# A change to a kernel

A Trainium2 kernel in raw Bass. Each change is traced through the code before it is run; then its result is given, and at the end why.

## The inputs

The reference program's inputs, by name, type and shape:

~~~text
L0_attn_hidden_states: float32 [16, 256, 128]
L0_attn_Wq: float32 [128, 128]
L0_attn_bq: float32 [128]
L0_attn_Wk: float32 [128, 128]
L0_attn_bk: float32 [128]
L0_attn_Wv: float32 [128, 128]
L0_attn_bv: float32 [128]
L0_attn_Wfq: float32 [128, 128]
L0_attn_bfq: float32 [128]
L0_attn_Wfk: float32 [128, 128]
L0_attn_bfk: float32 [128]
L0_ffn_norm_scale: float32 [128]
L0_ffn_gate_w: float32 [32, 128]
L0_ffn_gate_b: float32 [32]
L0_ffn_w1: float32 [32, 256, 128]
L0_ffn_b1: float32 [32, 256]
L0_ffn_w2: float32 [32, 128, 128]
L0_ffn_b2: float32 [32, 128]
~~~

## The kernel

This version passes the check below. Parts that the changes do not touch are left out, as marked.

~~~python
from contextlib import ExitStack
import concourse.bass as bass
from concourse import mybir
P = 128
H = 128
NTOK = 4096
NTILE = NTOK // P
NCHUNK = 2
CT = NTILE // NCHUNK
NE = 32
TOPK = 4
PAIRS = CT * TOPK
GT = 4
EW = 3 * H
ST = -(-(CT * TOPK + NE - 1) // (2 * GT)) * 2 * GT
NG = ST // GT
GW = GT * H
SLOTS = ST * P
NB = CT // 2
NHEAD = 16
HD = H // NHEAD
# ... lines 22 to 28 left out
NGF = NCHUNK * NG
# ... lines 30 to 43 left out
def sweep(eng, lead, n, tail, body, cut=None, late=None, steps=2):
    for k in range(lead):
        body(k, k % 2, k // 2)
    for first, stop, run in ((lead, cut or n, body), (cut or n, n, late)):
        if first < stop:
            assert (stop - first) % steps == 0 and first % 2 == 0
            with eng.Fori(0, (stop - first) // steps) as i:
                for j in range(steps):
                    run(i * steps + (first + j), j % 2, i * (steps // 2) + (first + j) // 2)
    for k in range(n, n + tail):
        (late or body)(k, k % 2, k // 2)
def live(k, lag, n):
    return not isinstance(k, int) or 0 <= k - lag < n
def wait_count(eng, sem, count):
    if not isinstance(count, int) or count > 0:
        eng.wait_ge(sem, count)
def build(nc, x, wq, bq, wk, bk, wvT, bv, wfqT, bfq, wfkT, bfk,
          nscale, gwT, gate_b, w12T, b1, b2, out, xs, ys):
    with ExitStack() as ctx:
        def sb(name, shape, dt=F32):
            return ctx.enter_context(nc.sbuf_tensor(name, shape, dt))
        def sem(name):
            return ctx.enter_context(nc.semaphore(name))
        X = sb("X", [P, NTILE * H])
        U = sb("U", [P, NTILE * H])
        W = sb("W", [P, NE * EW])
        YG = sb("YG", [P, PAIRS, H])
        xrow = sb("xrow", [P, 2, GW])
# ... lines 72 to 78 stand in the diff
        ident = sb("ident", [P, P])
        centre = sb("centre", [P, P])
        overH = sb("overH", [3, P], BF16)
        before = sb("before", [P, P], BF16)
        ones = sb("ones", [P, P], BF16)
        parts_on = sb("parts_on", [96, P], BF16)
        expert_no = sb("expert_no", [P, NE], BF16)
        slot_no = sb("slot_no", [NE, ST])
        steps128 = sb("steps128", [NE, CT])
# ... lines 88 to 122 left out
        chosen = sb("chosen", [P, NCHUNK * PAIRS * NE], BF16)
        place = sb("place", [P, PAIRS * NE])
        mask = sb("mask", [P, CT * NE], BF16)
        pairsum = sb("pairsum", [P, GT * 2 * NE], BF16)
        tsum = sb("tsum", [P, NRG * NE], BF16)
        counts = sb("counts", [NE, 1])
        over = sb("over", [NE, CT])
        ntiles = sb("ntiles", [NE, 1], BF16)
        span = sb("span", [NE, 1])
# ... lines 132 to 138 stand in the diff
        row = sb("row", [P, NCHUNK * PAIRS], I32)
        dlog = sb("dlog", [P, PAIRS])
        elog = sb("elog", [P, PAIRS])
        esum = sb("esum", [P, CT])
        erec = sb("erec", [P, CT])
        wtop = sb("wtop", [P, NCHUNK * PAIRS])
# ... lines 145 to 151 stand in the diff
        kvd = sb("kvd", [P, 2, KVW])
# ... lines 153 to 159 stand in the diff
        HT = PS[:, 6, :]
        YP = PS[:, 7, :]
        LOG = [PS[:, 2, 0:GT * NE], PS[:, 5, 0:GT * NE]]
        RANK = PS[:, 3, :]
        CNT = PS[0:NE, 4, 0:1]
# ... lines 165 to 170 stand in the diff
        x_rest_loaded = sem("x_rest_loaded")
        router_loaded = sem("router_loaded")
        b_loaded = sem("b_loaded")
        attn_loaded = sem("attn_loaded")
        w_loaded = sem("w_loaded")
        zero_ready = sem("zero_ready")
        filled = [sem(f"filled{c}") for c in range(NCHUNK)]
        const_step = sem("const_step")
        chain = sem("chain")
# ... lines 180 to 187 left out
        weighted = sem("weighted")
# ... lines 189 to 196 left out
        topi_done = sem("topi_done")
# ... lines 198 to 200 left out
        tsum_ready = sem("tsum_ready")
# ... lines 202 to 206 left out
        rows_ready = sem("rows_ready")
        route_done = sem("route_done")
# ... lines 209 to 213 left out
        glu_ready = sem("glu_ready")
        lin_ready = sem("lin_ready")
        swish_ready = sem("swish_ready")
        hid_ready = sem("hid_ready")
# ... lines 218 to 221 left out
        combined = sem("combined")
# ... lines 223 to 227 left out
        w_ready = sem("w_ready")
# ... lines 229 to 241 left out
        attn_done = sem("attn_done")
# ... lines 243 to 248 left out
        zero = YG[:, 0:PAIRS // 2, :].rearrange("p a h -> p (a h)")
        ZW = PAIRS // 2 * H
# ... lines 251 to 254 left out
        def w1_pair(k):
            return W[:, bass.ds(k * (2 * EW), 2 * EW)].rearrange("p (e n) -> p e n", n=EW)[:, :, 0:2 * H]
        block = ctx.enter_context(nc.Block())
        @block.sync
        def _(sp):
            for g in range(NRG):
                t = slice(g * GT, (g + 1) * GT)
                sp.dma_start(X[:, g * GW:(g + 1) * GW].rearrange("p (t h) -> p t h", h=H), x_v[0][:, t])\
# ... lines 263 to 291 left out
            def experts(f):
                def load(c, k, r):
                    t0 = f * (NGF + 3) + c * NG
                    wait_count(sp, turned, k + (t0 - 4 if c == 0 and isinstance(k, int) and k < 2 else t0 - 1))
                    sp.dma_start(xrow[:, r, :], xs_v[c][bass.ds(k, 1)].rearrange("g p n -> (g p) n"))\
                        .then_inc(xrow_loaded[r], 16)
                def store(c, k, r):
                    sp.wait_ge(yrow_ready, k + (f * NGF + c * NG + 1))
# ... lines 300 to 302 left out
                for c in range(NCHUNK):
                    sp.wait_ge(scattered[c], 16 * PAIRS * (f + 1))
# ... lines 305 to 318 left out
            for c in range(NCHUNK):
                for g in range(NCG):
                    sp.wait_ge(b2_added, NCHUNK + c + 1)
                    sp.wait_ge(combined, PAIRS * (NCHUNK + c) + CG * TOPK * (g + 1))
# ... lines 323 to 327 left out
        def _(pool):
# ... lines 329 to 342 left out
            step(g.iota(expert_no[:], [[1, NE]], base=0, channel_multiplier=0, allow_small_or_imprecise_dtypes=True))
# ... lines 344 to 354 left out
            hb = headblock[:].rearrange("p (b d) -> p b d", d=HD)
            step(g.affine_select(out=hb, in_=hb, compare_op=ALU.is_ge, fill=0.0,
                                 base=0, pattern=[[-HD, NHEAD], [0, HD]], channel_multiplier=1))
            step(g.affine_select(out=headcol[:], in_=headcol[:], compare_op=ALU.is_ge, fill=0.0,
                                 base=0, pattern=[[-HD, NHEAD]], channel_multiplier=1))
            pool.wait_ge(const_step, made[0])
            step(g.affine_select(out=hb, in_=hb, compare_op=ALU.is_ge, fill=0.0,
                                 base=HD - 1, pattern=[[HD, NHEAD], [0, HD]], channel_multiplier=-1))
            step(g.affine_select(out=headcol[:], in_=headcol[:], compare_op=ALU.is_ge, fill=0.0,
                                 base=HD - 1, pattern=[[HD, NHEAD]], channel_multiplier=-1))
            assert made[0] == NCONST
            g.memset(YG[:, 0:PAIRS // 2, :], 0.0).then_inc(zero_ready, 1)
            def keep_to_experts(f, c, i):
                k, part = divmod((36 * i + (2750 if c else -50)) // 10, 10)
                if k < 1:
                    return
                if part >= 7 and k < NGF:
                    pool.wait_ge(xT_ready, f * NGF + k + 1)
                elif part >= 5 and k >= 3:
                    pool.wait_ge(hidT_ready, f * NGF + k - 2)
                elif part >= 2:
                    pool.wait_ge(turned, f * (NGF + 3) + k + 1)
                elif k > 1:
                    pool.wait_ge(multiplied, f * (NGF + 2) + k - 1)
            def keep_to_front(i):
                if 20 <= i < 32 and (i - 20) % 3 == 0:
                    pool.wait_ge(mask_ready, NRG + (i - 20) // 3 + 1)
                elif 36 <= i < 36 + NE // 2:
                    pool.wait_ge(w_ready, i - 35)
# ... lines 384 to 389 left out
            def keep_to_attention(c, i):
                ph = NCHUNK + c
                k, part = divmod((i - 9 - 2 * c) * 355 // 100, 10)
                if 0 <= k <= NB + 1 and part < 4:
# ... lines 394 to 402 left out
            def scatter(ph):
# ... lines 404 to 406 left out
                pool.wait_ge(rows_ready, CT * ph + GT)
                if ph < NCHUNK:
                    pool.wait_ge(filled[c], 16 * NZ)
                for t in range(CT):
                    if t and t % GT == 0:
                        pool.wait_ge(rows_ready, CT * ph + t + GT)
                    for k in range(TOPK):
# ... lines 414 to 419 left out
                        i = c * PAIRS + t * TOPK + k
# ... lines 421 to 424 left out
            def gather(ph):
# ... lines 426 to 431 left out
                for t in range(CT):
                    if ph and t % CG == 0:
                        pool.wait_ge(combined, PAIRS * (ph - 1) + TOPK * (t + CG))
                    wait_count(pool, gathered[t % 2], 16 * TOPK * ((ph * CT + t) // 2))
                    for k in range(TOPK):
# ... lines 437 to 440 left out
                        i = c * PAIRS + t * TOPK + k
                        pool.indirect_dma_start(
                            out=YG[:, t * TOPK + k, :], out_offset=None,
# ... lines 444 to 451 left out
        def _(act):
# ... lines 453 to 456 left out
            def route(ph, n):
# ... lines 458 to 460 left out
                if ph >= NCHUNK:
                    act.wait_ge(scattered[c], 16 * PAIRS * (ph // NCHUNK))
                def rows(first, stop):
                    for t in SCALAR_TILES[first:stop]:
# ... lines 465 to 470 left out
                for q in range(NRG):
# ... lines 472 to 474 left out
                    a.activation(tT[:, q % 2, :], TP[q % 2], ACT.Copy, scale=scale_col[:, 0:1]).then_inc(tT_done, 1)
# ... lines 476 to 478 left out
                for t in range(CT):
                    xt = X[:, (c * CT + t) * H:(c * CT + t + 1) * H]
# ... lines 481 to 484 left out
                    a.activation(xt, xt, ACT.Identity, scale=bscale[:, t:t + 1], bias=bshift[:, t:t + 1])\
                        .then_inc(base_done, 1)
                act.wait_ge(dlog_ready, ph + 1)
                a.activation(elog[:], dlog[:], ACT.Exp).then_inc(elog_ready, 1)
            def experts(f):
                g0, t0, m0 = f * NGF, f * (NGF + 3), f * (NGF + 2)
                def step(k, r, m):
                    s = 1 - r
                    if live(k, 4, NGF):
                        act.wait_ge(multiplied, k + (m0 - 1))
                        wait_count(act, yrow_stored[r], (m + (g0 // 2 - 2)) * 16)
# ... lines 496 to 503 stand in the diff
                        a.activation(hidT[:, s, :], HT, ACT.Copy).then_inc(hidT_ready, 1)
                    if live(k, 0, NGF):
                        act.wait_ge(turned, k + (t0 + 1))
                        wait_count(act, multiplied, k + (m0 - 1))
                        a.activation(xT[:, r, :], TP[r], ACT.Copy, bias=1.0).then_inc(xT_ready, 1)
                sweep(act, 8, NGF, 4, step, steps=4)
            def attention(c, n):
                n0, a0, b0 = c * NB, c * (NB + 2), c * (NB + 1)
                normalise(n)
                act.wait_ge(norm_ready, n + 1)
                def norm_rows(k, s):
                    wait_count(act, qkv_turned, k + (a0 - 1))
# ... lines 516 to 519 left out
                def step(k, r, m):
                    s = 1 - r
                    if live(k, -1, NB):
                        norm_rows(k + 1, s)
                    if live(k, 0, NB):
                        act.wait_ge(qkv_turned, k + (a0 + 1))
                        a.activation(aT[:, r, :], PS[:, 0, 0:2 * H], ACT.Copy).then_inc(aT_ready, 1)
                    if live(k, 2, NB):
                        act.wait_ge(qkv_turned, k + (a0 + 1))
                        wait_count(act, ctx_kv_done, k + (b0 - 2))
                        a.activation(qT[:, r, :], PS[:, 1, 0:2 * H], ACT.Copy).then_inc(qT_ready, 1)
                    if live(k, 1, NB):
                        act.wait_ge(nmax_ready, k + n0)
                        wait_count(act, ctx_kv_done, k + (b0 - 2))
                        for i in range(4):
                            a.activation(esm[:, s, i, :], PS[:, 2 + 2 * s + i // 2, (i % 2) * H:(i % 2 + 1) * H], ACT.Exp,
                                         bias=nmax[:, s, i:i + 1], accum_out=ssum[:, s, i:i + 1]).then_inc(esm_ready, 1)
                    if c == 0 and live(k, 1, NB):
                        act.wait_ge(srec_ready, k + n0)
                        for i in range(2):
                            a.activation(vext[:, s, i, 0:H], PS[:, 2 + 2 * s + i, 2 * H:3 * H], ACT.Copy,
                                         scale=vext[:, s, i, H:H + 1]).then_inc(v_copied, 1)
                norm_rows(0, 0)
                sweep(act, 4, NB - 2, 5, step)
            for c in range(NCHUNK):
# ... lines 545 to 551 stand in the diff
                    act.wait_ge(b2_turned, f * NCHUNK + c + 1)
                    for i in range(2):
                        a.activation(weightsT[c][i], PS[:, 2 * i:2 * i + 2, :].rearrange("p b n -> p (b n)"), ACT.Copy)\
                            .then_inc(b2_copied, 1)
            add_b2(0)
            experts(0)
            for c in range(NCHUNK):
                attention(c, NCHUNK + 2 * c)
                route(NCHUNK + c, NCHUNK + 2 * c + 1)
# ... lines 561 to 563 left out
        def _(dve):
            v = nc.vector
            linked = [0]
            def link(ins):
                linked[0] += 1
                ins.then_inc(chain, 1)
                dve.wait_ge(chain, linked[0])
            def stats(t, c):
                v.bn_stats(st[:, bass.ds(t * 6, 6)], X[:, bass.ds(t * H, H)]).then_inc(stats_done[c], 1)
            def normalise(c, done, n, rows):
# ... lines 574 to 576 left out
                v.tensor_tensor(sum2[:], s6[:, 1, :], s6[:, 4, :], ALU.add).then_inc(chain, 1)
                v.tensor_tensor(dif[:], s6[:, 1, :], s6[:, 4, :], ALU.subtract).then_inc(chain, 1)
                link(v.tensor_tensor(var[:], s6[:, 2, :], s6[:, 5, :], ALU.add))
                link(v.scalar_tensor_tensor(dif[:], dif[:], 0.25, dif[:], ALU.mult, ALU.mult))
                link(v.scalar_tensor_tensor(var[:], var[:], 1.0 / H, dif[:], ALU.mult, ALU.add))
                link(v.tensor_scalar(vq[:, 0:CT], var[:], EPS, None, ALU.add))
                v.scalar_tensor_tensor(vq[:, CT:2 * CT], vq[:, 0:CT], EPS, var[:], ALU.mult, ALU.add)\
                    .then_inc(var_ready, 1)
                dve.wait_ge(std_ready, n + 1)
                link(v.reciprocal(rs[:], vq[:]))
                v.scalar_tensor_tensor(nshift[:], sum2[:], -0.5, rs[:, rows], ALU.mult, ALU.mult)\
                    .then_inc(norm_ready, 1)
            def route(ph, n, between=None):
                c = ph % NCHUNK
                normalise(c, 1 if ph < NCHUNK else 3, n, slice(CT, 2 * CT))
                link(v.tensor_scalar(bscale[:], rs[:, 0:CT], 0.5, 1.0, ALU.mult, ALU.add))
                v.scalar_tensor_tensor(bshift[:], sum2[:], -0.25, rs[:, 0:CT], ALU.mult, ALU.mult).then_inc(res_ready, 1)
                dve.wait_ge(norm_ready, n + 1)
                if ph >= NCHUNK:
                    dve.wait_ge(scattered[c], 16 * PAIRS * (ph // NCHUNK))
                for t in VECTOR_TILES:
                    i = (c * CT + t) * H
                    v.tensor_scalar(U[:, i:i + H], X[:, i:i + H], rs[:, CT + t:CT + t + 1], nshift[:, t:t + 1],
                                    ALU.mult, ALU.add).then_inc(u2_done, 1)
                if between:
                    between()
                if ph == 0:
# ... lines 604 to 609 stand in the diff
                    dve.wait_ge(logits_done, Q + 1)
                    for t in tiles:
                        lg = LOG[q % 2][:, (t - q * GT) * NE:(t - q * GT + 1) * NE]
                        v.max(top[:, t * 8:t * 8 + 8], lg).then_inc(top_done, 1)
                    for t in tiles:
                        dve.wait_ge(top_done, CT * ph + t + 1)
                        lg = LOG[q % 2][:, (t - q * GT) * NE:(t - q * GT + 1) * NE]
                        v.max_index(topi[:, t * 8:t * 8 + 8], top[:, t * 8:t * 8 + 8], lg)\
                            .then_inc(topi_done, 1)
                    dve.wait_ge(topi_done, CT * ph + (q + 1) * GT)
# ... lines 620 to 626 stand in the diff
                    two = pairsum[:].rearrange("p (t k e) -> p t k e", k=2, e=NE)
                    m = mask[:, q * GT * NE:(q + 1) * GT * NE]
                    with nc.allow_low_precision(reason="sums of at most one 1, then of at most four"):
                        link(v.tensor_tensor(two, ch[:, :, 0:2], ch[:, :, 2:4], ALU.add))
                        v.tensor_tensor(m.rearrange("p (t e) -> p t e", e=NE), two[:, :, 0], two[:, :, 1], ALU.add)\
                            .then_inc(mask_ready, 1)
                        if q < NRG - 1:
                            dve.wait_ge(mask_ready, Q + 1)
                            v.tensor_reduce(tsum[:, q * NE:(q + 1) * NE], m.rearrange("p (t e) -> p e t", e=NE),
                                            X_AXIS, ALU.add).then_inc(tsum_ready, 1)
                t8 = top[:].rearrange("p (t k) -> p t k", k=8)
                tk = [P, CT, TOPK]
                v.tensor_tensor(dlog[:].rearrange("p (t k) -> p t k", k=TOPK), t8[:, :, 0:TOPK],
                                t8[:, :, 0:1].broadcast_to(tk), ALU.subtract).then_inc(dlog_ready, 1)
                dve.wait_ge(counted, ph + 1)
                link(v.tensor_copy(counts[:], CNT))
                link(v.tensor_scalar(over[:], steps128[:], counts[:, 0:1], None, ALU.is_lt))
                with nc.allow_low_precision(reason="integers up to 16"):
                    v.tensor_reduce(ntiles[:], over[:], X_AXIS, ALU.add).then_inc(ntiles_ready, 1)
                dve.wait_ge(spans_done, ph + 1)
                v.tensor_copy(base[:], BASE).then_inc(based, 1)
# ... lines 648 to 654 stand in the diff
                def slots(first, stop):
                    n = stop - first
                    pr = slice(first * TOPK, stop * TOPK)
                    ch = chosen[:, (c * CT + first) * TOPK * NE:(c * CT + stop) * TOPK * NE]
# ... lines 659 to 665 stand in the diff
                def slots_to_rows(first, stop):
                    pr = slice(first * TOPK, stop * TOPK)
                    link(v.tensor_scalar(pos_a[:, pr], pos[:, pr], P - 1, 2, ALU.bitwise_and, ALU.logical_shift_left))
                    link(v.tensor_scalar(pos_b[:, pr], pos[:, pr], 7, GT - 1, ALU.logical_shift_right, ALU.bitwise_and))
                    link(v.tensor_tensor(pos_a[:, pr], pos_a[:, pr], pos_b[:, pr], ALU.bitwise_or))
                    link(v.tensor_scalar(pos_b[:, pr], pos[:, pr], 9, 9, ALU.logical_shift_right, ALU.logical_shift_left))
                    v.tensor_tensor(row[:, c * PAIRS + first * TOPK:c * PAIRS + stop * TOPK], pos_a[:, pr], pos_b[:, pr],
                                    ALU.bitwise_or).then_inc(rows_ready, stop - first)
                def tile_experts():
                    dve.wait_ge(eid_done, ph + 1)
                    v.tensor_scalar(eid[:, c * ST:(c + 1) * ST], EID, float(NE - 1), float(EW), ALU.min, ALU.mult)\
                        .then_inc(route_done, 1)
                def end():
                    v.tensor_scalar(ended[:], slot_no[:], span[:, 0:1], None, ALU.is_ge).then_inc(ended_ready, 1)
                def rows(first, stop):
                    slots(first, stop)
                    slots_to_rows(first, stop)
# ... lines 683 to 693 left out
                def weights():
                    dve.wait_ge(elog_ready, ph + 1)
                    el = elog[:].rearrange("p (t k) -> p t k", k=TOPK)
                    link(v.tensor_reduce(esum[:], el, X_AXIS, ALU.add))
                    link(v.reciprocal(erec[:], esum[:]))
                    link(v.scalar_tensor_tensor(wtop[:, c * PAIRS:(c + 1) * PAIRS].rearrange("p (t k) -> p t k", k=TOPK),
                                                el, 0.5, erec[:].rearrange("p (t o) -> p t o", o=1).broadcast_to(tk),
                                                ALU.mult, ALU.mult))
                return slots, slots_to_rows, weights
            def split(src, rest, dst):
                link(v.tensor_copy(dst[:], src[:]))
                link(v.tensor_tensor(rest[:], src[:], dst[:], ALU.subtract))
                for q in (1, 2):
                    link(v.tensor_copy(dst[NE * q:NE * q + NE, :], rest[NE * q:NE * q + NE, :]))
                link(v.tensor_tensor(rest[64:96, :], rest[64:96, :], dst[64:96, :], ALU.subtract))
                v.tensor_copy(dst[64:96, :], rest[64:96, :]).then_inc(bias_ready, 1)
            class Combine:
                def __init__(self, t, r, m, c, f):
                    self.t, self.r, self.m, self.c, self.f, self.ph = t, r, m, c, f, f * NCHUNK + c
                def add(self, j):
                    t, base = self.t, PAIRS * self.ph
                    if j == 0:
                        dve.wait_ge(gathered[self.r], (self.m + (self.ph * CT // 2 + 1)) * (16 * TOPK))
                    else:
                        dve.wait_ge(combined, t * TOPK + (base + j))
                    xt = X[:, bass.ds(t * H + self.c * CT * H, H)]
                    v.scalar_tensor_tensor(xt, YG[:, bass.ds(t * TOPK + j, 1), :].rearrange("p o h -> p (o h)"),
                                           wtop[:, bass.ds(t * TOPK + (self.c * PAIRS + j), 1)], xt,
                                           ALU.mult, ALU.add).then_inc(combined, 1)
                def stats(self):
                    dve.wait_ge(combined, self.t * TOPK + (PAIRS * self.ph + TOPK))
                    stats(self.t + self.c * CT, self.c)
            def experts(f):
                g0, t0, m0 = f * NGF, f * (NGF + 3), f * (NGF + 2)
                def step(k, r, adding=None):
                    s = 1 - r
                    h1 = H1[s].rearrange("p (q g f) -> p g q f", q=GT, g=2)
                    def add(j):
                        if adding:
                            adding.add(j)
                    add(0)
                    if live(k, 1, NGF):
                        dve.wait_ge(multiplied, k + m0)
                        wait_count(dve, swish_ready, k + (g0 - 2))
                        v.tensor_scalar(glu[:, s, :].rearrange("p (q f) -> p q f", q=GT), h1[:, 0],
                                        LIMIT, None, ALU.min).then_inc(glu_ready, 1)
                    add(1)
                    if live(k, 1, NGF):
                        wait_count(dve, hid_ready, k + (g0 - 2))
                        v.tensor_scalar(lin[:, s, :].rearrange("p (q f) -> p q f", q=GT), h1[:, 1],
                                        -LIMIT, LIMIT, ALU.max, ALU.min).then_inc(lin_ready, 1)
                    add(2)
                    if live(k, 1, NGF):
                        dve.wait_ge(swish_ready, k + g0)
# ... lines 748 to 755 stand in the diff
                if f == 0:
                    dve.wait_ge(b2_added, NCHUNK)
                dve.wait_ge(base_done, CT * (f * NCHUNK + 1))
                for k in range(4):
                    step(k, k % 2)
                with dve.Fori(0, (COMB_A - 4) // 4) as i:
                    for j in range(4):
                        step(i * 4 + (4 + j), j % 2)
                with dve.Fori(0, CTA // 2) as i:
                    for j in range(4):
                        step(i * 4 + (COMB_A + j), j % 2, Combine(i * 2 + j // 2, j // 2, i, 0, f) if j % 2 else None)
                for k in range(COMB_A + 2 * CTA, NGF + 1):
# ... lines 768 to 786 stand in the diff
                            stats(c * CT + t, c)
            def attention(c, n):
                n0, a0, b0 = c * NB, c * (NB + 2), c * (NB + 1)
                normalise(c, 2, n, slice(0, CT))
                def step(k, r):
                    s = 1 - r
                    t = (k - COMB_B) // 2
                    adding = c == 0 and r == 0 and 0 <= t < CTB
                    tile = Combine(t, t % 2, t // 2, NCHUNK - 1, 0)
                    def add(j):
                        if adding:
                            tile.add(j)
                    if live(k, 1, NB):
                        dve.wait_ge(qkv_turned, k + (a0 + 1))
                        v.tensor_reduce(nmax[:, s, :].rearrange("p (a b) -> p a b", a=2),
                                        PS[:, 2 + 2 * s:4 + 2 * s, 0:2 * H].rearrange("p a (b h) -> p a b h", b=2),
                                        X_AXIS, ALU.max, negate=True).then_inc(nmax_ready, 1)
                    add(0)
                    if live(k, 3, NB):
                        dve.wait_ge(ctx_kv_done, k + (b0 - 1))
# ... lines 807 to 820 stand in the diff
                    if live(k, 1, NB):
                        dve.wait_ge(esm_ready, (k + n0) * 4)
                        wait_count(dve, ctx_kv_done, k + (b0 - 2))
                        v.reciprocal(vext[:, s, :, H:H + 1],
                                     ssum[:, s, :].rearrange("p (a b) -> p a b", b=2)[:, :, 1:2]).then_inc(srec_ready, 1)
                        if c:
                            dve.wait_ge(srec_ready, k + n0)
                            v.tensor_tensor(vext[:, s, :, 0:H], PS[:, 2 + 2 * s:4 + 2 * s, 2 * H:3 * H],
                                            vext[:, s, :, H:H + 1].broadcast_to([P, 2, H]), ALU.mult)\
                                .then_inc(v_copied, 2)
                    if live(k, 2, NB):
                        dve.wait_ge(ctx_kv_done, k + (b0 - 1))
                        v.tensor_tensor(kvd[:, r, 0:H], KV[:, 0:H], headblock[:], ALU.mult).then_inc(kvd_ready, 1)
                        v.tensor_tensor(kvd[:, r, H:KVW], headcol[:], KV[:, H:H + 1].broadcast_to([P, NHEAD]),
                                        ALU.mult).then_inc(kvd_ready, 1)
                    add(3)
                    if live(k, 3, NB):
                        dve.wait_ge(attn_done, k + (n0 - 2))
# ... lines 839 to 844 left out
                dve.wait_ge(attn_done, n0 + NB)
            link(v.memset(parts_on[:], 0.0))
            for r in range(3):
                link(v.memset(parts_on[NE * r:NE * r + 1, :], 1.0))
            for s in range(2):
                link(v.memset(vext[:, s, :, H:H + 2], 1.0))
            for c in range(NCHUNK):
# ... lines 852 to 861 left out
                if c == 0:
                    dve.wait_ge(b_loaded, 16 * NB12)
                    split(b1_f, b1_r, b1_p)
                    link(v.tensor_tensor(centre[:], centre[:], ident[:], ALU.add))
                    v.tensor_scalar(centre[:], centre[:], scale_col[:, 0:1], None, ALU.mult).then_inc(centre_ready, 1)
            dve.wait_ge(fold_done, 1)
            dve.wait_ge(attn_loaded, 16 * NATTN)
            v.tensor_copy(qkvW[:, 0:2 * H], PS[:, 6, 0:2 * H]).then_inc(fold_copied, 1)
            v.tensor_tensor(abias_f[:, 0:2 * H], abias_f[:, 0:2 * H], PS[0:96, 7, 0:2 * H], ALU.add).then_inc(fold_copied, 1)
            dve.wait_ge(fold_copied, 2)
            split(abias_f, abias_r, abias_p)
            def add_b2(f):
                dve.wait_ge(base_done, CT * NCHUNK * (f + 1))
# ... lines 875 to 886 stand in the diff
                    b = 0 if c else 4
                    v.tensor_tensor(xc, xc, PS[:, b:b + 4, :].rearrange("p b n -> p (b n)"), ALU.add).then_inc(b2_added, 1)
            add_b2(0)
            experts(0)
            combine(0, CTA, CT)
            attention(0, NCHUNK)
            slots, slots_to_rows, weights = route(NCHUNK, NCHUNK + 1, lambda: combine(NCHUNK - 1, CTB, CTB + 6))
            slots(GT, CT)
# ... lines 895 to 907 left out
        def _(pe):
# ... lines 909 to 913 left out
            def route(ph):
                c = ph % NCHUNK
                def turned(q):
# ... lines 917 to 919 left out
                    t0 = (c * CT + q * GT) * H
                    turn(TP[q % 2], U[:, t0:t0 + GW], GT).then_inc(uT_done, 1)
                def scores(q):
                    pe.wait_ge(tT_done, ph * NRG + q + 1)
                    if ph == q == 0:
                        pe.wait_ge(bias_ready, 1)
                    wait_count(pe, topi_done, (ph * NRG + q - 1) * GT)
                    te.matmul(LOG[q % 2].rearrange("p (t e) -> p t e", e=NE), parts_on[:],
                              gb_p[:].rearrange("p (o e) -> p o e", o=1).broadcast_to([96, GT, NE]), start=True, stop=False)
                    for i in range(GT):
                        last = te.matmul(LOG[q % 2][:, i * NE:(i + 1) * NE], tT[:, q % 2, i * P:(i + 1) * P], gw[:],
                                         start=False, stop=(i == GT - 1))
                    last.then_inc(logits_done, 1)
# ... lines 933 to 939 stand in the diff
                        for i in range(GT):
                            last = te.matmul(CNT, own[i], ones[:, 0:1], start=False, stop=(i == GT - 1))
                        last.then_inc(counted, 1)
                    te.matmul(RANK[:, first:stop], before[:], mask[:, first:stop], start=(q == 0), stop=False)
                    for i in range(GT - 1):
                        n = GT - 1 - i
                        te.matmul(RANK[:, first + (i + 1) * NE:stop].rearrange("p (t e) -> p t e", e=NE), ones[:],
                                  own[i].rearrange("p (o e) -> p o e", o=1).broadcast_to([P, n, NE]),
                                  start=False, stop=(q == NRG - 1 and n == 1))
                    if q < NRG - 1:
# ... lines 950 to 952 left out
                        te.matmul(RANK[:, stop:end].rearrange("p (t e) -> p t e", e=NE), ones[:],
                                  ts.rearrange("p (o e) -> p o e", o=1).broadcast_to([P, (end - stop) // NE, NE]),
# ... lines 955 to 966 left out
                te.matmul(BASE, ntiles[:, 0:1].broadcast_to([NE, P]), starts128[:], start=True, stop=True)\
# ... lines 968 to 971 left out
            def experts(f):
                g0 = f * NGF
# ... lines 974 to 978 left out
                def step(k, r, m):
                    s = 1 - r
                    if live(k, 0, NGF):
                        pe.wait_ge(xrow_loaded[r], (m + (g0 // 2 + 1)) * 16)
                        wait_count(pe, xT_ready, k + (g0 - 1))
                        last = turn(TP[r], xrow[:, r, :], GT)
                        if not live(k, 3, NGF):
                            last.then_inc(turned, 1)
                    if live(k, 3, NGF):
                        pe.wait_ge(hid_ready, k + (g0 - 2))
                        wait_count(pe, hidT_ready, k + (g0 - 3))
                        turn(HT, hid[:, s, :], GT).then_inc(turned, 1)
# ... lines 991 to 998 stand in the diff
                                             start=True, stop=True)
                        if not live(k, 3, NGF):
                            last.then_inc(multiplied, 1)
                    if live(k, 3, NGF):
                        es = experts_of(k - 3)
                        pe.wait_ge(hidT_ready, k + (g0 - 2))
                        wait_count(pe, yrow_ready, k + (g0 - 3))
                        for q in range(GT):
# ... lines 1007 to 1010 left out
                sweep(pe, 8, NGF, 3, step, steps=8)
            def attention(c):
                n0 = c * NB
                def step(k, r, m):
                    s = 1 - r
                    if live(k, 1, NB):
                        pe.wait_ge(aT_ready, k + n0)
                        wait_count(pe, v_copied, (k + (n0 - 2)) * 2)
                        for i in range(2):
                            o = PS[:, 2 + 2 * s + i, 0:3 * H]
                            te.matmul(o, parts_on[:], abias_p[:], start=True, stop=False)
                            te.matmul(o, aT[:, s, i * P:(i + 1) * P], qkvW[:], start=False, stop=True)
                    if live(k, 0, NB):
                        pe.wait_ge(arow_ready, (k + (n0 + 1)) * 2)
                        wait_count(pe, aT_ready, k + n0)
                        last = turn(PS[:, 0, :], arow[:, r, :], 2)
                        if not live(k, 2, NB):
                            last.then_inc(qkv_turned, 1)
                    if live(k, 2, NB):
                        pe.wait_ge(esm_ready, (k + (n0 - 1)) * 4)
                        wait_count(pe, qT_ready, k + (n0 - 2))
                        for i in range(2):
                            last = te.transpose(PS[:, 1, i * P:(i + 1) * P], esm[:, r, 2 * i, :], ident[:])
                        last.then_inc(qkv_turned, 1)
                    if live(k, 3, NB):
                        pe.wait_ge(kvd_ready, (k + (n0 - 2)) * 2)
                        pe.wait_ge(qT_ready, k + (n0 - 2))
                        wait_count(pe, attn_done, k + (n0 - 3))
                        for i in range(2):
                            last = te.matmul(CTX[:, i, :], qT[:, s, i * P:(i + 1) * P], kvd[:, s, :],
                                             start=True, stop=True)
                        if not live(k, 2, NB):
                            last.then_inc(ctx_kv_done, 1)
                    if live(k, 2, NB):
                        pe.wait_ge(v_copied, (k + (n0 - 1)) * 2)
                        wait_count(pe, kvd_ready, (k + (n0 - 2)) * 2)
                        for i in range(2):
                            last = te.matmul(KV, esm[:, r, 2 * i + 1, :], vext[:, r, i, :], start=(i == 0), stop=(i == 1))
                        last.then_inc(ctx_kv_done, 1)
                sweep(pe, 4, NB, 3, step, steps=4)
            pe.wait_ge(const_step, NCONST)
            pe.wait_ge(router_loaded, 16 * NROUTER)
            for c in range(NCHUNK):
                route(c)
            pe.wait_ge(attn_loaded, 16 * NATTN)
            for n, (w, wf) in enumerate(((wq_s, wfq_s), (wk_s, wfk_s))):
                te.matmul(PS[:, 6, n * H:(n + 1) * H], w[:], wf[:], start=True, stop=True)
            for n, wf in enumerate((wfq_s, wfk_s)):
# ... lines 1059 to 1065 stand in the diff
                    if c:
                        pe.wait_ge(b2_copied, 2 * (f * NCHUNK + c))
                    for b in range(NRG):
                        last = turn(PS[:, b, :], place[:, b * GW:(b + 1) * GW], GT)
                    last.then_inc(b2_turned, 1)
                for c in range(NCHUNK):
                    for i in range(2):
                        pe.wait_ge(b2_copied, 2 * (f * NCHUNK + c) + i + 1)
                        for t in range(CT // 2):
                            last = te.matmul(PS[:, (0 if c else 4) + 2 * i + t // GT, t % GT * H:(t % GT + 1) * H],
                                             weightsT[c][i][:, t * P:(t + 1) * P], b2_s[:], start=True, stop=True)
                    last.then_inc(b2_done, 1)
            pe.wait_ge(w_loaded, 16 * NW)
            pe.wait_ge(b1_spread, 16 * 3)
# ... lines 1080 to 1086 stand in the diff
                    .then_inc(shift_done, 1)
            sweep(pe, 2, NE // 2, 0, shift)
# ... lines 1089 to 1097 stand in the diff
                pe.wait_ge(yrow_ready, (f + 1) * NGF)
                if f == 0:
# ... lines 1100 to 1106 stand in the diff
def kernel(L0_attn_hidden_states, L0_attn_Wq, L0_attn_bq, L0_attn_Wk, L0_attn_bk, L0_attn_Wv, L0_attn_bv,
           L0_attn_Wfq, L0_attn_bfq, L0_attn_Wfk, L0_attn_bfk, L0_ffn_norm_scale, L0_ffn_gate_w, L0_ffn_gate_b,
           L0_ffn_w1, L0_ffn_b1, L0_ffn_w2, L0_ffn_b2):
    import numpy as np
    import concourse.bacc as bacc
    from concourse.bass_utils import run_bass_kernel_spmd
    arr = {n: np.asarray(a) for n, a in (
        ("x", L0_attn_hidden_states), ("wq", L0_attn_Wq), ("bq", L0_attn_bq), ("wk", L0_attn_Wk), ("bk", L0_attn_bk),
        ("wv", L0_attn_Wv), ("bv", L0_attn_bv), ("wfq", L0_attn_Wfq), ("bfq", L0_attn_bfq), ("wfk", L0_attn_Wfk),
# ... lines 1116 to 1140 left out
~~~

## The check

Each version is built for the chip and then run in the instruction-level simulator with its race detector on. The run must end, and the outputs must be finite and agree with the reference within bounds. A version can fail by a data race, a semaphore race, a deadlock, NaN or inf, wrong values, a read of memory that it has not written, or a refusal by the build. The simulator fills memory that was never written with NaN and refuses most reads of bytes that still belong to an earlier tile.

## Change 1, to the kernel above

~~~diff
--- before.py
+++ after.py
@@ -72,7 +72,6 @@
         xT = sb("xT", [P, 2, GW])
         glulin = sb("glulin", [P, 2, 2, GW])
         glu, lin = glulin[:, 0], glulin[:, 1]
-        swish = sb("swish", [P, 2, GW])
         hid = sb("hid", [P, 2, GW])
         hidT = sb("hidT", [P, 2, GW])
         yrow = sb("yrow", [P, 2, GW])
@@ -132,7 +131,6 @@
         ended = sb("ended", [NE, ST], BF16)
         eid = sb("eid", [1, NCHUNK * ST], I32)
         base = sb("base", [P, NE])
-        where = sb("where", [P, CT * NE])
         pos = sb("pos", [P, PAIRS], I32)
         pos_a = sb("pos_a", [P, PAIRS], I32)
         pos_b = sb("pos_b", [P, PAIRS], I32)
@@ -145,7 +143,7 @@
         arow = sb("arow", [P, 2, 2 * H])
         aT = hidT[:, 0].rearrange("p (s n) -> p s n", s=2)
         nmax = sb("nmax", [P, 2, 4])
-        esm = swish[:].rearrange("p s (a h) -> p s a h", a=4)
+        esm = sb("esm", [P, 2, 4, H])
         ssum = sb("ssum", [P, 2, 4])
         vext = sb("vext", [P, 2, 2, H + 2])
         qT = hidT[:, 1].rearrange("p (s n) -> p s n", s=2)
@@ -153,7 +151,6 @@
         weightsT = [[glulin[:, 0].rearrange("p s n -> p (s n)"), glulin[:, 1].rearrange("p s n -> p (s n)")],
                     [xT[:].rearrange("p s n -> p (s n)"), hidT[:].rearrange("p s n -> p (s n)")]]
         drec = sb("drec", [P, 2, NHEAD])
-        ctxs = sb("ctxs", [P, 2, H])
         PS = ctx.enter_context(nc.psum_tensor("PS", [P, 8, 512], F32))
         TP = [PS[:, 0, :], PS[:, 1, :]]
         H1 = [PS[:, 2:4, :].rearrange("p a n -> p (a n)"), PS[:, 4:6, :].rearrange("p a n -> p (a n)")]
@@ -165,6 +162,8 @@
         SPAN = PS[0:NE, 4, 2:3]
         BASE = PS[:, 4, 4:4 + NE]
         EID = PS[0:1, 4, 64:64 + ST]
+        EXPERT = PS[:, 4, 384:384 + NE]
+        WTOP = [PS[:, 5, 256 + c * PAIRS:256 + (c + 1) * PAIRS] for c in range(NCHUNK)]
         KV = PS[:, 6, 0:H + 2]
         CTX = PS[:, 7, 0:2 * KVW].rearrange("p (a n) -> p a n", a=2)
         x_loaded = [sem(f"x_loaded{g}") for g in range(NRG)]
@@ -496,8 +495,9 @@
                         a.activation(yrow[:, r, :], YP, ACT.Copy).then_inc(yrow_ready, 1)
                     if live(k, 2, NGF):
                         act.wait_ge(glu_ready, k + (g0 - 1))
-                        wait_count(act, hid_ready, k + (g0 - 3))
-                        a.activation(swish[:, r, :], glu[:, r, :], ACT.Gelu_apprx_sigmoid).then_inc(swish_ready, 1)
+                        a.activation(H1[r].rearrange("p (q g f) -> p g q f", q=GT, g=2)[:, 0],
+                                     glu[:, r, :].rearrange("p (q f) -> p q f", q=GT), ACT.Gelu_apprx_sigmoid)\
+                            .then_inc(swish_ready, 1)
                     if live(k, 3, NGF):
                         act.wait_ge(turned, k + (t0 + 1))
                         wait_count(act, multiplied, k + (m0 - 2))
@@ -545,7 +545,7 @@
                 route(c, c)
             def shifted_w1(k, r, m):
                 act.wait_ge(shift_done, k + 1)
-                a.activation(w1_pair(k), PS[:, 2 + r, :].rearrange("p (e n) -> p e n", e=2), ACT.Copy).then_inc(w_ready, 1)
+                a.activation(w1_pair(k), TP[r].rearrange("p (e n) -> p e n", e=2), ACT.Copy).then_inc(w_ready, 1)
             sweep(act, 0, NE // 2, 0, shifted_w1)
             def add_b2(f):
                 for c in range(NCHUNK):
@@ -604,6 +604,7 @@
                     dve.wait_ge(router_loaded, 16 * NROUTER)
                     split(gb_f, gb_r, gb_p)
                     dve.wait_ge(const_step, NCONST)
+                link(v.tensor_copy(EXPERT, expert_no[:]))
                 for q in range(NRG):
                     Q = ph * NRG + q
                     tiles = range(q * GT, (q + 1) * GT)
@@ -620,7 +621,7 @@
                     ti = topi[:, q * GT * 8:(q + 1) * GT * 8].rearrange("p (t k o) -> p t k o", k=8, o=1)[:, :, 0:TOPK]
                     ch = chosen[:, (c * CT + q * GT) * TOPK * NE:(c * CT + (q + 1) * GT) * TOPK * NE]
                     link(v.tensor_tensor(ch.rearrange("p (t k e) -> p t k e", k=TOPK, e=NE),
-                                         expert_no[:].rearrange("p (a o e) -> p a o e", a=1, o=1)
+                                         EXPERT.rearrange("p (a o e) -> p a o e", a=1, o=1)
                                          .broadcast_to([P, GT, TOPK, NE]),
                                          ti.broadcast_to([P, GT, TOPK, NE]), ALU.is_equal))
                     ch = ch.rearrange("p (t k e) -> p t k e", k=TOPK, e=NE)
@@ -648,7 +649,7 @@
                 v.tensor_copy(span[:], SPAN).then_inc(based, 1)
                 dve.wait_ge(based, 2 * ph + 2)
                 def begins(first, stop):
-                    link(v.tensor_tensor(where[:, first * NE:stop * NE].rearrange("p (t e) -> p t e", e=NE),
+                    link(v.tensor_tensor(RANK[:, first * NE:stop * NE].rearrange("p (t e) -> p t e", e=NE),
                                          RANK[:, first * NE:stop * NE].rearrange("p (t e) -> p t e", e=NE),
                                          base[:].rearrange("p (o e) -> p o e", o=1)
                                          .broadcast_to([P, stop - first, NE]), ALU.add))
@@ -659,7 +660,7 @@
                     pl = place[:, first * TOPK * NE:stop * TOPK * NE]
                     link(v.tensor_tensor(pl.rearrange("p (t k e) -> p t k e", k=TOPK, e=NE),
                                          ch.rearrange("p (t k e) -> p t k e", k=TOPK, e=NE),
-                                         where[:, first * NE:stop * NE].rearrange("p (t o e) -> p t o e", o=1, e=NE)
+                                         RANK[:, first * NE:stop * NE].rearrange("p (t o e) -> p t o e", o=1, e=NE)
                                          .broadcast_to([P, n, TOPK, NE]), ALU.mult))
                     with nc.allow_low_precision(reason="one integer and zeros"):
                         link(v.tensor_reduce(pos[:, pr], pl.rearrange("p (t e) -> p t e", e=NE), X_AXIS, ALU.add))
@@ -748,8 +749,9 @@
                         dve.wait_ge(lin_ready, k + g0)
                         if live(k, 3, NGF):
                             dve.wait_ge(turned, k + (t0 + 1))
-                        v.scalar_tensor_tensor(hid[:, s, :], lin[:, s, :], 1.0, swish[:, s, :], ALU.add, ALU.mult)\
-                            .then_inc(hid_ready, 1)
+                        v.scalar_tensor_tensor(hid[:, s, :].rearrange("p (q f) -> p q f", q=GT),
+                                               lin[:, s, :].rearrange("p (q f) -> p q f", q=GT), 1.0, h1[:, 0],
+                                               ALU.add, ALU.mult).then_inc(hid_ready, 1)
                     add(3)
                     if adding and f == 0:
                         adding.stats()
@@ -768,19 +770,23 @@
                     step(k, k % 2)
             def combine(ph, first, stop):
                 c = ph % NCHUNK
+                bank = 6 if c else 0
                 if ph != NCHUNK:
                     dve.wait_ge(b2_added, ph // NCHUNK * NCHUNK + NCHUNK)
                 for t0 in range(first, stop, 2):
                     for r in range(2):
                         dve.wait_ge(gathered[r], 16 * TOPK * ((ph * CT + t0) // 2 + 1))
+                    if t0 > first:
+                        dve.wait_ge(combined, PAIRS * ph + TOPK * (t0 - 2))
                     for k in range(TOPK):
                         for t in (t0, t0 + 1):
                             if k:
                                 dve.wait_ge(combined, PAIRS * ph + TOPK * t0 + 2 * (k - 1) + t % 2 + 1)
                             xt = X[:, (c * CT + t) * H:(c * CT + t + 1) * H]
+                            part = PS[:, bank, t % GT * H:(t % GT + 1) * H]
                             w = c * PAIRS + t * TOPK + k
-                            v.scalar_tensor_tensor(xt, YG[:, t * TOPK + k, :], wtop[:, w:w + 1], xt,
-                                                   ALU.mult, ALU.add).then_inc(combined, 1)
+                            v.scalar_tensor_tensor(part if k < TOPK - 1 else xt, YG[:, t * TOPK + k, :], wtop[:, w:w + 1],
+                                                   part if k else xt, ALU.mult, ALU.add).then_inc(combined, 1)
                     if ph < NCHUNK:
                         for t in (t0, t0 + 1):
                             dve.wait_ge(combined, PAIRS * ph + TOPK * (t0 + 2) - 2 + t % 2 + 1)
@@ -807,14 +813,15 @@
                         v.reciprocal(drec[:], CTX[:, :, H:KVW]).then_inc(drec_ready, 1)
                         add(1)
                         dve.wait_ge(drec_ready, k + (n0 - 2))
-                        v.tensor_tensor(ctxs[:].rearrange("p a (h d) -> p a h d", d=HD),
+                        v.tensor_tensor(CTX[:, :, 0:H].rearrange("p a (h d) -> p a h d", d=HD),
                                         CTX[:, :, 0:H].rearrange("p a (h d) -> p a h d", d=HD),
                                         drec[:].rearrange("p a (h o) -> p a h o", o=1).broadcast_to([P, 2, NHEAD, HD]),
                                         ALU.mult).then_inc(ctxs_ready, 1)
                         add(2)
                         dve.wait_ge(ctxs_ready, k + (n0 - 2))
                         xt = X[:, bass.ds((k - 3) * (2 * H) + c * CT * H, 2 * H)]
-                        v.tensor_tensor(xt, xt, ctxs[:].rearrange("p a n -> p (a n)"), ALU.add).then_inc(attn_done, 1)
+                        xt = xt.rearrange("p (a n) -> p a n", a=2)
+                        v.tensor_tensor(xt, xt, CTX[:, :, 0:H], ALU.add).then_inc(attn_done, 1)
                     else:
                         add(1)
                         add(2)
@@ -875,12 +882,14 @@
                 if f:
                     dve.wait_ge(combined, PAIRS * (NCHUNK + 1))
                 for c in range(NCHUNK):
+                    link(v.tensor_copy(WTOP[c], wtop[:, c * PAIRS:(c + 1) * PAIRS]))
+                for c in range(NCHUNK):
                     if c:
                         dve.wait_ge(b2_turned, f * NCHUNK + c)
                     v.tensor_tensor(place[:].rearrange("p (t e) -> p t e", e=NE),
                                     chosen[:, c * PAIRS * NE:(c + 1) * PAIRS * NE].rearrange("p (t e) -> p t e", e=NE),
-                                    wtop[:, c * PAIRS:(c + 1) * PAIRS].rearrange("p (t o) -> p t o", o=1)
-                                    .broadcast_to([P, PAIRS, NE]), ALU.mult).then_inc(weighted, 1)
+                                    WTOP[c].rearrange("p (t o) -> p t o", o=1).broadcast_to([P, PAIRS, NE]), ALU.mult)\
+                        .then_inc(weighted, 1)
                 for c in range(NCHUNK):
                     dve.wait_ge(b2_done, f * NCHUNK + c + 1)
                     xc = X[:, c * CT * H:(c + 1) * CT * H]
@@ -933,7 +942,7 @@
                 def rank(q):
                     pe.wait_ge(mask_ready, ph * NRG + q + 1)
                     if q == 0:
-                        wait_count(pe, route_done, ph)
+                        wait_count(pe, rows_ready, CT * ph)
                     first, stop, end = q * GT * NE, (q + 1) * GT * NE, CT * NE
                     own = [mask[:, first + i * NE:first + (i + 1) * NE] for i in range(GT)]
                     if q == NRG - 1:
@@ -991,8 +1000,7 @@
                     if live(k, 1, NGF):
                         es = experts_of(k - 1)
                         pe.wait_ge(xT_ready, k + g0)
-                        wait_count(pe, glu_ready, k + (g0 - 2))
-                        wait_count(pe, lin_ready, k + (g0 - 2))
+                        wait_count(pe, hid_ready, k + (g0 - 2))
                         for q in range(GT):
                             h1 = H1[s][:, q * 2 * H:(q + 1) * 2 * H]
                             last = te.matmul(h1, xT[:, s, q * P:(q + 1) * P], W[:, bass.ds(es[q], 2 * H)],
@@ -1059,7 +1067,6 @@
                 last = te.matmul(PS[0:96, 7, n * H:(n + 1) * H], bqk_s[:, n:n + 1].broadcast_to([P, 96]), wf[:],
                                  start=True, stop=True)
             last.then_inc(fold_done, 1)
-            pe.wait_ge(route_done, NCHUNK)
             def add_b2(f):
                 for c in range(NCHUNK):
                     pe.wait_ge(weighted, f * NCHUNK + c + 1)
@@ -1080,7 +1087,7 @@
             pe.wait_ge(centre_ready, 1)
             def shift(k, r, m):
                 wait_count(pe, w_ready, k - 1)
-                o = PS[:, 2 + r, :].rearrange("p (e n) -> p e n", e=2)
+                o = TP[r].rearrange("p (e n) -> p e n", e=2)
                 te.matmul(o, centre[:], w1_pair(k), start=True, stop=False)
                 te.matmul(o, overH[:], b1_3[:, bass.ds(k * (4 * H), 4 * H)].rearrange("p (e n) -> p e n", e=2),
                           start=False, stop=True)\
@@ -1089,9 +1096,11 @@
             pe.wait_ge(w_ready, NE // 2)
             pe.wait_ge(b_loaded, 16 * NB12)
             pe.wait_ge(fold_copied, 2)
+            pe.wait_ge(rows_ready, CT * NCHUNK)
             add_b2(0)
             for f in range(2):
                 pe.wait_ge(route_done, (f + 1) * NCHUNK)
+                pe.wait_ge(rows_ready, CT * (f + 1) * NCHUNK)
                 if f == 0:
                     pe.wait_ge(b2_added, NCHUNK)
                 experts(f)
@@ -1100,7 +1109,7 @@
                     pe.wait_ge(bias_ready, 3)
                     for c in range(NCHUNK):
                         if c:
-                            pe.wait_ge(route_done, NCHUNK + c)
+                            pe.wait_ge(rows_ready, CT * (NCHUNK + c))
                         attention(c)
                         route(NCHUNK + c)
             add_b2(1)
~~~

### Trace

1. The diff, in order.
- SBUF: `swish`, `where` and `ctxs` go; `esm` gets its own [P,2,4,H].
- PSUM names: `EXPERT` is bank 4, columns 384:416; `WTOP` is bank 5, 256:320 and 320:384.
- ACT experts: the swish goes to the gate half of `H1[r]`; its `hid_ready` wait goes.
- ACT and PE shift: banks 2 and 3 become `TP`, banks 0 and 1.
- DVE route: copy into `EXPERT`, compare from it; `begins` adds in place in `RANK` (bank 3) and `slots` reads it there.
- DVE experts: `hid` reads `h1[:, 0]`.
- `combine`: partial sums in bank 0 or 6, one more `combined` wait.
- Attention: in-place scaling in `CTX` (bank 7).
- `add_b2`: `WTOP` copies.
- PE waits: `rows_ready` for `route_done` in `rank` and before attention; `hid_ready` for `glu_ready`/`lin_ready`; one `route_done` wait removed; two `rows_ready` waits added.

2. Space and operands. Per partition 4096 B (`swish`), 2048 B (`where`) and 1024 B (`ctxs`) go, and 4096 B (`esm`) come, so SBUF shrinks. With CT = 16, PAIRS = 64 and ST = 96, EID ends at column 160, below 384. Every new PSUM write is fp32. Each VectorE op takes one PSUM tensor: `EXPERT` beside `ti`, `RANK` beside `base` or `ch`, `part` beside `YG`, `h1[:, 0]` beside `lin`, `CTX` beside `drec` or `xt`, `WTOP[c]` beside `chosen`. The Trainium skill's PSUM page allows at most one. Closed.

3. Does `EXPERT` survive and is it filled? For ph 0 the copy follows `dve.wait_ge(const_step, NCONST)`, and `link` waits for it. PE's printed `CNT` matmul (bank 4) is in `if q == NRG - 1`, behind the last `mask_ready`, which follows the last compare on VectorE. H1[1] destroys the columns in the experts phase, yet each route copies them again. Closed for the printed lines.

4. Is `RANK` overwritten before `slots` reads it? In route(1), `rank(0)` waits for rows_ready 16, after all of phase 0's rows. Attention(1), writing banks 2 to 5, waits for rows_ready 48. add_b2(0), which turns into banks 0 to 3, waits for 32. The order inside lines 683-693 is left out, but each printed PE overwriter has a full row count ahead of it. Closed.

5. Shift without `route_done`. It writes banks 0 and 1. `scores(3)` of route(1) waited for tT_done 8, so ACT's reads of both TP banks are complete. VectorE meanwhile reads banks 3 and 4 for routing. For k = 2, w_ready 1 frees bank 0. Closed by `tT_done` and `w_ready`.

6. `WTOP`. Could the b2 matmuls for c=0 (banks 4 to 7) destroy `WTOP[1]` early? PE waits for weighted f*2+2 before turning chunk 1, and starts the b2 matmuls later. The turns use banks 0 to 3. The copy at f=1 follows combine(2), when the last H1[1] has been consumed. Closed.

7. `combine`. First pair t0: k=0 reads `xt` and writes `part`; k=1 and 2 update `part` after a wait on their own predecessor; k=3 reads `part` and writes `xt`. Slots are t%4. For t0=first+4 the added wait is TOPK*(t0-2) = TOPK*(first+2), exactly the end of the pair that used those slots. Across the call boundary at CTB+6, the last pair's k=1 waits already exceed TOPK*(CTB+4), which covers pair CTB+2. Bank 0 after experts(0): VectorE's step 48 waited for multiplied 48, so the last TP[0] turn and its ACT copy are done. Bank 6 during route(2): attention(0) has ended through `attn_done`. For phase 3, gathered rows imply HT is finished, and `b2_added` 4 covers the b2 matmuls in bank 6. Closed.

8. Attention. `CTX` is scaled after `drec_ready`, added after `ctxs_ready`, and PE rewrites bank 7 after attn_done k+(n0-3). Its predecessor group is k-4, so the count fits. Closed.

9. Experts, PE side. Step k writes H1[s] for group k-1; the former user is group k-3. `wait_count(pe, hid_ready, k + (g0 - 2))` means groups 0 to k-3 have produced `hid`, hence both halves and the swish have been read. k=3: hid_ready 1, group 0. k=2: count 0, no wait, the bank pair is fresh. No cycle: hid of k-3 needs nothing from PE step k.

10. Experts, ACT against VectorE. Group j uses `H1[j%2]`, for j=0 banks 2 and 3. The view "p (q g f) -> p g q f" with g=2, f=128 gives 256 columns per q, so bank 2 holds gate and linear halves of q 0 and 1, bank 3 those of q 2 and 3. VectorE at k=1 issues `glu` (reads the gate half, glu_ready 1) and next `lin`, which reads `h1[:, 1]` in banks 2 and 3. ACT at k=2 does `act.wait_ge(glu_ready, k + (g0 - 1))`, value 1 at f=0, then writes `H1[0]` gate half in banks 2 and 3.

11. Does something order that ACT write against `lin`? VectorE waits for this group's swish_ready only after issuing `lin`. ACT has no `lin_ready` wait, and the removed hid_ready count k+(g0-3) concerned an earlier group. In a middle trip, k=10, group 8: ACT's printed earlier wait is multiplied ≥ 9+m0, which means PE finished step 9. That step waited for hid_ready 7 (f=0), groups 0 to 6, not lin of group 8. `lin` of group 8 waits only for hid_ready 7, from VectorE itself. The last group, 47, has the same pair. Before the change ACT wrote SBUF here, so nothing was needed.

12. Is that a fault though the columns differ? The PSUM page of the Trainium skill says ScalarE and VectorE, reads and writes alike, collide in one bank and quadrant even at disjoint columns. Both span all partitions. ACT is released by completion of `glu`, exactly when `lin` can run over 512 elements per partition, so overlap is the normal schedule from group 0 on.

13. Weighing. The other accesses are ordered by named counts. The swish write beside the `lin` read is unordered in every group and lies in the same two banks. The forecast is a PSUM bank conflict between ScalarE and VectorE in the first experts phase. The remaining doubt is whether the detector counts disjoint columns in one bank.

Verdict before the run: it fails with a data race (chance of passing: 14 in 100).

### Result

The version failed with a data race.

~~~text
PsumBankConflict: PSUM bank conflict (core 0): DVE READ(PS) and the earlier PE WRITE(PS) both use PSUM bank 4, partitions 0-31, and nothing orders them: the earlier instruction is PE instruction #36 and engine DVE is only synchronized with PE instructions through #22.
Prior Instruction I-5472 :  PE Matmult wait:S[tsum_ready]>=1 out=[dt.float32@PS_set+2048:[[4096, 32], [1, 1]]] in=[dt.bfloat16@ones_set:[[128, 128], [1, 1]], dt.bfloat16@tsum_set:[[128, 128], [1, 32]]] start_tensor_calc=True stop_tensor_calc=False tile_size=(128, 32) tile_position=(0, 0) 
Current Instruction I-3397 : DVE TensorTensor wait:S[topi_done]>=8 out=[dt.bfloat16@chosen_set+512:[[4096, 128], [1, 512]]] in=[dt.float32@PS_set+2432:[[4096, 128], [0, 4], [0, 4], [1, 32]], dt.uint32@topi_set+32:[[128, 128], [8, 4], [1, 4], [0, 32]]] op=AluOpType.is_equal  update:S[chain]++1
~~~

## Trying a fix

The current instruction is VectorE's `is_equal` for q=1 (`chosen` +512, `topi_done` 8), reading `EXPERT` at PS+2432: bank 4, column 384. The earlier one is PE #36, writing `CNT` at PS+2048, bank 4, from `tsum` after `tsum_ready` 1; VectorE has synchronized with PE only through #22. `tsum_ready` 1 comes after the q=0 compare, so the left-out `CNT` matmul can run beside the q=1 compare. Step 3 saw only the last quarter's `CNT`. Change 1's `EXPERT` line set this off. `EXPERT` needs a bank idle throughout routing: banks 0 to 5 serve it, and bank 6 holds `combine` partials, so bank 7. The same slip is in experts: ACT's swish waits `glu_ready`, while `lin` still reads those `H1` banks; it needs `lin_ready` too.

~~~diff
--- before.py
+++ after.py
@@ -163,5 +163,5 @@
         BASE = PS[:, 4, 4:4 + NE]
         EID = PS[0:1, 4, 64:64 + ST]
-        EXPERT = PS[:, 4, 384:384 + NE]
+        EXPERT = PS[:, 7, 384:384 + NE]
         WTOP = [PS[:, 5, 256 + c * PAIRS:256 + (c + 1) * PAIRS] for c in range(NCHUNK)]
         KV = PS[:, 6, 0:H + 2]
@@ -496,4 +496,5 @@
                     if live(k, 2, NGF):
                         act.wait_ge(glu_ready, k + (g0 - 1))
+                        act.wait_ge(lin_ready, k + (g0 - 1))
                         a.activation(H1[r].rearrange("p (q g f) -> p g q f", q=GT, g=2)[:, 0],
                                      glu[:, r, :].rearrange("p (q f) -> p q f", q=GT), ACT.Gelu_apprx_sigmoid)\
~~~

PE's fold writes bank 7 only after `mask_ready` 8, behind the last compare of route(1). Attention's `CTX` and the experts' `YP` are likewise ordered around routes 2 and 3, and each route copies `EXPERT` anew. For group k-2, `lin_ready` k+(g0-1) is the exact count, and that `lin` needs no later swish, so no cycle arises. The remaining risk is another bank conflict or a deadlock on `rows_ready` through the left-out order of rows. Chance of passing: 77 in 100.

The patched version passed the check.

The pass confirms that bank 7 is free for `EXPERT` under this check (the patched version was not run on a chip). The move cures the reported conflict and keeps the constant in PSUM. The `lin_ready` wait was not run alone, so its need rests on the code; it gives up the overlap of the swish with `lin` of the same group. The code line of the earlier `CNT` matmul is left out; the message gives its wait and operands. The order around route 3 and the absence of other uses of bank 7 rest partly on left-out lines, and there the try leans on the pass.

## Why change 1 failed

The rule is in the message and in the Trainium skill's PSUM page: two engines that access one bank and quadrant at the same time collide even at disjoint columns, giving an error status and mostly wrong reads. Before the change the compare read `expert_no` in SBUF, and the swish wrote SBUF, so neither pair existed. A chip is exposed whenever the two overlap; how often they do is not run.

The trace in hindsight. The forecast of a data race was right, but for another fault than the one reported: steps 10 to 12 decided it, on ScalarE's swish write against the `lin` read. That second fault is real by the code, but no run showed it; the patched version removes it with `act.wait_ge(lin_ready, k + (g0 - 1))`.

Step 3 ended "Closed for the printed lines", which holds for those lines alone and was not enough: the printed `CNT` matmul has `start=False`, which points to an earlier matmul into bank 4, and that one stands in the left-out lines.

Step 13, "The other accesses are ordered by named counts": false, the `EXPERT` read is not. Its forecast of a conflict "between ScalarE and VectorE in the first experts phase" also missed: the run reported TensorE and VectorE in route ph 0, q = 1.

Step 13's doubt is settled: the checker does count disjoint columns, 0 and 384, of one bank.

To carry over. When an operand moves from SBUF into a PSUM bank, list every access of another engine to that bank in the same quadrants, at whatever columns, and see that each is ordered with the operand's own accesses. Take a `start=False` matmul with no opening matmul in print as a sign that an earlier one may be left out.
